# A change to a kernel

A Trainium2 kernel in raw Bass. Each change is traced through the code before it is run; then its result is given, and at the end why.

## The inputs

From the reference program:

~~~python
kernel_name = 'mk_xattn_seq_d2_seqx_r8_d16588'
_drawn_inputs = setup_inputs
def setup_inputs(seed: int=0):
    np.random.seed(seed)
    _w = jnp.asarray
    def _rec_inputs():
        import jax
        import jax.numpy as jnp
        _rk = jax.random.key(seed)
        x = -0.0002928 + 1 * jax.random.normal(jax.random.fold_in(_rk, 1), (8, 100, 128), jnp.float32)
        _lenS = 100 - jax.random.randint(jax.random.fold_in(_rk, 7), (8,), 0, max(1, 100 // 4) + 1, jnp.int32)
        _lenS2 = 1444 - jax.random.randint(jax.random.fold_in(_rk, 8), (8,), 0, max(1, 1444 // 4) + 1, jnp.int32)
        _ctx_1024P = jax.random.normal(jax.random.fold_in(_rk, 11), (8, 16, 128), jnp.float32)
        _ctx_1024c = jax.random.dirichlet(jax.random.fold_in(_rk, 511), 0.3 * jnp.ones((16,), jnp.float32), (8, 1444))
        _ctx_1024t = jnp.einsum('bsk,bkd->bsd', _ctx_1024c, _ctx_1024P)
        _ctx_1024t = _ctx_1024t * jax.lax.rsqrt(jnp.mean(jnp.square(_ctx_1024t)) + 1e-12) * 0.953939
        ctx_1024 = -1.39393e-06 + 0.999914 * (_ctx_1024t + 0.3 * jax.random.normal(jax.random.fold_in(_rk, 611), (8, 1444, 128), jnp.float32))
        return (x, ctx_1024)
    x, ctx_1024 = _rec_inputs()
    def _L0_xattn_setup():
        import jax, jax.numpy as jnp
        import numpy as np
        B, Q, KV = (2, 256, 256)
        D_MODEL = 128
        N_HEADS = 16
        D_KV = 64
        EPS = 1e-06
        key = jax.random.key(seed)
        ks = jax.random.split(key, 7)
        s = 0.02
        return {'hidden_states': jax.random.normal(ks[0], (B, Q, D_MODEL), jnp.float32), 'key_value_states': jax.random.normal(ks[1], (B, KV, D_MODEL), jnp.float32), 'wq': jax.random.normal(ks[2], (D_MODEL, N_HEADS * D_KV), jnp.float32) * s, 'wk': jax.random.normal(ks[3], (D_MODEL, N_HEADS * D_KV), jnp.float32) * s, 'wv': jax.random.normal(ks[4], (D_MODEL, N_HEADS * D_KV), jnp.float32) * s, 'wo': jax.random.normal(ks[5], (N_HEADS * D_KV, D_MODEL), jnp.float32) * s, 'norm_w': jnp.ones((D_MODEL,), jnp.float32)}
    _L0_xattn_all = _L0_xattn_setup()
    _L0_xattn_in = {k: v for k, v in _L0_xattn_all.items() if k in ('wq', 'wk', 'wv', 'wo', 'norm_w')}
    del _L0_xattn_all
    def _L1_xattn_setup():
        import jax, jax.numpy as jnp
        import numpy as np
        B, SR, SF, D = (8, 256, 256, 128)
        key = jax.random.key(seed)
        k1, k2 = jax.random.split(key)
        H_real = jax.random.normal(k1, (B, SR, D), dtype=jnp.float32)
        H_fake = jax.random.normal(k2, (B, SF, D), dtype=jnp.float32)
        return {'H_real': H_real, 'H_fake': H_fake}
    _L1_xattn_all = _L1_xattn_setup()
    _L1_xattn_in = {k: v for k, v in _L1_xattn_all.items() if k in ()}
    del _L1_xattn_all
    return {'x': x, 'ctx_1024': ctx_1024, 'L0_xattn_wq': _L0_xattn_in['wq'], 'L0_xattn_wk': _L0_xattn_in['wk'], 'L0_xattn_wv': _L0_xattn_in['wv'], 'L0_xattn_wo': _L0_xattn_in['wo'], 'L0_xattn_norm_w': _L0_xattn_in['norm_w']}
def setup_inputs(seed=0):
    import zlib
    import numpy as np
    out = dict(_drawn_inputs(seed))
    spreads = {'L0_xattn_norm_w': (1.0, 0.6)}
    factors = {'L0_xattn_wq': 2.854, 'L0_xattn_wk': 2.956}
    for name, (base, spread) in spreads.items():
        noise = np.random.default_rng([zlib.crc32(name.encode()), seed]).standard_normal(out[name].shape)
        drawn = base * np.exp(spread * noise) if base else spread * noise
        out[name] = jnp.asarray(drawn.astype(out[name].dtype))
    for name, factor in factors.items():
        out[name] = (out[name] * factor).astype(out[name].dtype)
    return out
~~~

## The kernel

This version passes the check below. Parts that the changes do not touch are left out, as marked.

~~~python
from contextlib import ExitStack
import concourse.bass as bass
from concourse import mybir
F32 = mybir.dt.float32
F32R = mybir.dt.float32r
ALU = mybir.AluOpType
ACT = mybir.ActivationFunctionType
AX = mybir.AxisListType
EPS = 1e-6
DH = 64
P = 128
QD = 32
def bass_two_cross_attentions(nc, x, ctx_in, wq, wk, wv, wo, norm_w, out):
    B, Q, D = x.shape
    S = ctx_in.shape[1]
    H = wq.shape[1] // DH
    HP = H // 2
# ... lines 18 to 27 stand in the diff
    NG = STEPS // 2
    ODD = ITEMS.index(LATE) // 2
    CHUNKS = [(0, 512), (512, 512), (1024, S - 1024)]
    NC = len(CHUNKS)
    TURN_SLOTS = [(0, 4), (4, 4), (8, 3)]
    DMA_LAG, HI_LAG, LO_LAG, PV_LAG = 3, 4, 5, 7
    TOTAL = STEPS * B + 2 * ODD + PV_LAG + 2
    LAST_LATE = STEPS * B + ITEMS.index(LATE)
    def item_at(step):
        b, s = divmod(step, STEPS)
        if step < 0 or b > B:
            return None
        item = ITEMS[s]
        return item if (1 <= b if item == LATE else b < B) else None
    def rows(item):
        return Q if item == LATE else min(P, R - P * item)
    def quadrants(item):
        return 2 if rows(item) <= 2 * QD else 4
    UPTO = []
    for step in range(STEPS * (B + 1)):
        UPTO.append((UPTO[-1] if UPTO else 0) + (item_at(step) is not None))
    def upto(step):
        return 0 if step < 0 else UPTO[min(step, len(UPTO) - 1)]
    GROUPS = [(b, g) for b in range(B + 1) for g in range(NG)
              if item_at(STEPS * b + 2 * g) is not None or item_at(STEPS * b + 2 * g + 1) is not None]
    def group_at(step, lag):
        b, s = divmod(step - lag, STEPS)
        return ((b, s // 2) if (b, s // 2) in GROUPS else None), s % 2
    def number(group):
        return GROUPS.index(group)
    def tiles(group, piece):
        b, g = group
        there = [t for t in range(2) if item_at(STEPS * b + 2 * g + t) is not None
                 and quadrants(item_at(STEPS * b + 2 * g + t)) > 2 * piece]
        return (there[0], len(there)) if there else None
    PIECES = [(group, piece) for group in GROUPS for piece in range(2) if tiles(group, piece)]
    def pieces_to(group, piece=1):
        return len([k for k in PIECES if k <= (group, piece)])
    def landed_value(group, piece):
        same = [k for k in PIECES if k[1] == piece and number(k[0]) % 2 == number(group) % 2 and k[0] <= group]
        return 16 * 8 * len(same)
    UNITS = []
    for b, g in GROUPS:
        if g != ODD:
            UNITS.append(("pair", b, g))
        else:
            if b >= 1:
                UNITS.append(("late", b - 1, g))
            if b < B:
                UNITS.append(("last", b, g))
    def unit_no(unit):
        return UNITS.index(unit) + 1
    def last_unit_no(group):
        b, g = group
# ... lines 82 to 87 stand in the diff
            return None
        b, g = group
        if g != ODD:
            return ("pair", b, g), half, 2
        unit = ("late", b - 1, g) if half == 0 else ("last", b, g)
        return (unit, 0, 1) if unit in UNITS else None
    def finished_at(step):
        had = product_at(step - 1)
        return had[0] if had is not None and had[1] == had[2] - 1 else None
    OUT_HEADS = {(4, "B"): range(0, 4), (5, "B"): range(4, 8), (6, "B"): range(8, 12), (7, "A"): range(12, 16)}
    OUT_STEP = 7
    ROW_STEP = 8
    FIN_STEP = 4
    CTX_STEPS = [11, 12, 13]
    ODD_PAIRS = {(2, "A"): 0, (3, "A"): 1, (8, "B"): 2, (9, "A"): 3, (10, "A"): 4, (10, "B"): 5}
# ... lines 103 to 110 stand in the diff
        if b == 0:
            if place == "A" and s < HP - 1:
                yield "pair", 0, s + 1
        elif b % 2 == 1:
            if (s, place) in ODD_PAIRS and b + 1 < B:
                yield "pair", b + 1, ODD_PAIRS[s, place]
        elif (s, place) in EVEN_PAIRS and b < B:
            yield "pair", b, EVEN_PAIRS[s, place]
# ... lines 119 to 122 left out
        if (s, place) == (ROW_STEP, "A") and 1 <= b <= B:
            yield "rows", b - 1, 0
        if s in CTX_STEPS and place == "A" and b + 1 < B:
            yield "ctx", b + 1, CTX_STEPS.index(s)
    USES = [use for step in range(TOTAL) for place in "AB" for use in bank_uses(step, place)]
    def use_no(use):
        return USES.index(use) + 1
    HI_USES = [use for use in USES if use[0] in ("pair", "ctx")]
    def hi_no(use):
        return HI_USES.index(use) + 1
# ... lines 133 to 139 stand in the diff
        def sem(name):
            return stack.enter_context(nc.semaphore(name))
        ident = sb("ident", [P, P])
        lo_rows = sb("lo_rows", [P, 1])
        hi_rows = sb("hi_rows", [P, 1])
        norm_col = sb("norm_col", [P, 1])
        x_T = sb("x_T", [P, B * Q])
        xn_T = sb("xn_T", [P, B * Q])
        wqk = sb("wqk", [P, H * D])
        wvo = sb("wvo", [P, H * D])
        q_hi = sb("q_hi", [P, 2, R], F32R)
        q_lo = sb("q_lo", [P, 2, R], F32R)
        ctx_raw = sb("ctx_raw", [P, SLOTS, D])
        c_hi = [sb(f"c_hi{i}", [P, SLOTS, D], F32R) for i in range(2)]
        c_lo = [sb(f"c_lo{i}", [P, FULL, D], F32R) for i in range(2)]
# ... lines 155 to 166 stand in the diff
        x1_hi = sb("x1_hi", [P, Q], F32R)
        x1_lo = sb("x1_lo", [P, Q], F32R)
        x1_rows = sb("x1_rows", [P, D])
        late_T = sb("late_T", [P, Q])
        result = sb("result", [P, D])
        blocks = sb("blocks", [P, 2, 2, 4, SLOTS, QD])
        with ExitStack() as early:
# ... lines 174 to 177 left out
            x_sq = staged("x_sq", [P, B, D])
            wqT = staged("wqT", [P, HP * D])
            wkT = staged("wkT", [P, HP * D])
            x_rows = staged("x_rows", [P, B, D])
            xn_rows = staged("xn_rows", [P, B, D])
            stats = staged("stats", [P, 7, B])
            staged("gap", [P, H * D - 7 * B])
            wv_sb = staged("wv_sb", [P, H * DH])
            wo_sb = staged("wo_sb", [P, HP, D])
            wvT = staged("wvT", [P, HP * D])
        turned_p = sb("turned_p", [P, 5, 8, SLOTS, QD], F32R)
        LO_REGIONS = [0, 1, 3]
        HI_REGIONS = [2, 4]
        def lo_region(group):
            return LO_REGIONS[number(group) % 3]
# ... lines 193 to 197 left out
        ps_o = ps("ps_o", 1)
# ... lines 199 to 212 left out
        consts_ready = sem("consts_ready")
# ... lines 214 to 232 left out
        wvo_ready = sem("wvo_ready")
# ... lines 234 to 241 left out
        exped = sem("exped")
        tail_hi = sem("tail_hi")
        tail_split = sem("tail_split")
        block_turned = sem("block_turned")
        landed = [[sem(f"landed{piece}_{i}") for i in range(2)] for piece in range(2)]
        rounded = sem("rounded")
        remainder = sem("remainder")
        product = sem("product")
# ... lines 250 to 259 stand in the diff
        c_hi_done = sem("c_hi_done")
        c_lo_done = sem("c_lo_done")
        stack_steps = sem("stack_steps")
        tail_masked = sem("tail_masked")
        o_normed = sem("o_normed")
        x1_hi_done = sem("x1_hi_done")
        x1_split = sem("x1_split")
        stored = sem("stored")
        def need(eng, semaphore, value):
            if value > 0:
                eng.wait_ge(semaphore, value)
# ... lines 271 to 274 left out
        def cT_main(cT, c):
            j0, nj = TURN_SLOTS[c]
            return cT[:, 0:MAIN].rearrange("p (b j i) -> p j b i", b=4, i=QD)[:, j0:j0 + nj]
        def ps_main(bank, c):
            return bank[:, 0:P * TURN_SLOTS[c][1]].rearrange("p (j b i) -> p j b i", b=4, i=QD)
        def cT_tail(cT):
            return cT[:, MAIN:S]
        def ps_tail(bank):
            return bank[:, P * TURN_SLOTS[NC - 1][1]:P * TURN_SLOTS[NC - 1][1] + TAIL]
# ... lines 284 to 289 stand in the diff
            def load_ctx(b):
# ... lines 291 to 297 stand in the diff
                half = slice(512 * i, 512 * (i + 1))
                sp.dma_start(wq_sb[:, half], wq[:, half]).then_inc(wq_loaded[i], 16)
                sp.dma_start(wk_sb[:, half], wk[:, half]).then_inc(wk_loaded[i], 16)
                if i == 0:
                    sp.dma_start(norm_col[:, :], norm_w.rearrange("(d a) -> d a", a=1)).then_inc(norm_loaded, 16)
                    sp.wait_ge(consts_begun, 1)
                    load_ctx(0)
            sp.dma_start(wv_sb[:, :], wv).then_inc(wvo_loaded, 16)
            sp.dma_start(wo_sb[:, :, :], wo.rearrange("(g e) d -> e g d", e=P)).then_inc(wvo_loaded, 16)
            def spread(group):
                b, g = group
                n = number(group)
                sp.wait_ge(block_turned, 2 * upto(STEPS * b + 2 * g + 1))
                if n >= 3:
                    sp.wait_ge(product, last_unit_no(GROUPS[n - 3]))
                elif n == 2:
                    sp.wait_ge(wvo_ready, 4)
# ... lines 315 to 360 stand in the diff
                    else:
                        sp.wait_ge(ctx0_turned, NC)
                    sp.wait_ge(c_lo_done, 3 * (b + 1))
                    sp.wait_ge(stack_steps, 3 * (b + 1))
                    load_ctx(b + 1)
                if s == STORE_STEP and b >= 2:
                    sp.wait_ge(bank_read, use_no(("final", b - 2, 0)))
                    sp.dma_start(out[b - 2, :, :], result[0:Q, :]).then_inc(stored, 16)
            sp.wait_ge(bank_read, use_no(("final", B - 1, 0)))
            sp.dma_start(out[B - 1, :, :], result[0:Q, :]).then_inc(stored, 16)
            sp.wait_ge(stored, 16 * B)
        @block.gpsimd
        def _(pool):
            pool.memset(ident[:, :], 0.0).then_inc(ident_begun, 1)
            pool.wait_ge(ident_begun, 1)
            pool.affine_select(out=ident[:, :], in_=ident[:, :], compare_op=ALU.not_equal, fill=1.0,
                               base=0, pattern=[[-1, P]], channel_multiplier=1).then_inc(ident_ready, 1)
            pool.memset(ctx_raw[:, FULL, :], 0.0).then_inc(consts_begun, 1)
            pool.memset(lo_rows[:, :], 1.0).then_inc(consts_begun, 1)
            for i in range(2):
# ... lines 381 to 394 stand in the diff
                pool.tensor_copy(tail_a[:, :].bitcast(F32R), raw).then_inc(stack_steps, 1)
                pool.wait_ge(stack_steps, 3 * b + 1)
                pool.tensor_tensor(dst, raw, tail_a[:, :], ALU.subtract).then_inc(stack_steps, 1)
                pool.wait_ge(stack_steps, 3 * b + 2)
                pool.tensor_scalar(tail_a[:, :], tail_a[:, :], hi_rows[:, 0:1], None, ALU.mult)\
                    .then_inc(tail_masked, 1)
                pool.tensor_scalar(dst, dst.bitcast(F32), lo_rows[:, 0:1], None, ALU.mult)\
                    .then_inc(tail_masked, 1)
                pool.wait_ge(tail_masked, 2 * (b + 1))
                pool.tensor_tensor(dst, tail_a[:, :], dst.bitcast(F32), ALU.add)\
                    .then_inc(stack_steps, 1)
            pool.wait_ge(ctx_loaded, 16 * 4)
            stack_tail(0)
            def split_tail(step):
                item = item_at(step)
                if item is None:
# ... lines 411 to 422 stand in the diff
                    return
                t0, nt = tiles(group, piece)
                def part(region):
                    return turned_p[:, region].rearrange("p (t a) s j -> p t a (s j)", t=2)[
                        :, t0:t0 + nt, 2 * piece:2 * piece + 2, 0:FULL * QD]
# ... lines 428 to 436 stand in the diff
                        pool.wait_ge(product, unit_no(("late", b - 2, ODD)))
                    pool.wait_ge(ctx_loaded, 64 * (b + 1))
                    stack_tail(b)
                if s == ROW_STEP and 1 <= b < B:
                    pool.wait_ge(bank_read, use_no(("out", b - 1, 0)))
                    pool.tensor_copy(x1_hi[:, :], x1_T[:, :]).then_inc(x1_hi_done, 1)
                    pool.wait_ge(x1_hi_done, b)
                    pool.tensor_tensor(x1_lo[:, :], x1_T[:, :], x1_hi[:, :].bitcast(F32),
                                       ALU.subtract).then_inc(x1_split, 1)
        @block.scalar
        def _(act):
            def copy_wqT(half):
                act.wait_ge(wT_turned, 2 * half + 1)
                act.activation(wqT[:, 512 * half:512 * (half + 1)], WEIGHT_BANKS[0], ACT.Copy).then_inc(wqT_copied, 1)
            def copy_wkT(half):
                act.wait_ge(wT_turned, 2 * half + 2)
                act.activation(wkT[:, 512 * half:512 * (half + 1)], WEIGHT_BANKS[1], ACT.Copy).then_inc(wkT_copied, 1)
            def copy_wqk(k):
                i, bank = WQK_BANKS[k]
                act.wait_ge(wqk_made, k + 1)
                act.activation(wqk[:, 512 * i:512 * (i + 1)], bank, ACT.Copy,
# ... lines 458 to 479 left out
            act.activation(of_pair(q_hi, 0), in_bank(PAIR0_BANK), ACT.Copy).then_inc(pair0_hi, 1)
            for i in range(2):
                act.wait_ge(x_turned, i + 1)
                act.activation(x_T[:, 400 * i:400 * (i + 1)], (ps_o, ps_m)[i][:, 0, 0:400], ACT.Copy)\
                    .then_inc(xT_copied, 1)
            def round_bank(step, place):
                b, s = divmod(step, STEPS)
                for use in bank_uses(step, place):
                    what, bb, k = use
                    if what == "pair":
                        act.wait_ge(bank_made, use_no(use))
                        act.activation(of_pair(q_hi, k), in_bank(ps_m[:, 0]), ACT.Copy).then_inc(bank_hi, 1)
                    elif what == "ctx":
                        act.wait_ge(bank_made, use_no(use))
                        t = act.activation(cT_main(cT_hi[bb % 2], k), ps_main(ps_m[:, 0], k), ACT.Copy)
                        if k == NC - 1:
                            t = act.activation(cT_tail(cT_hi[bb % 2]), ps_tail(ps_m[:, 0]), ACT.Copy)
                        t.then_inc(bank_hi, 1)
            def exponential(step):
                item = item_at(step)
                if item is None:
                    return
# ... lines 502 to 510 stand in the diff
                n = number(group)
                t0, nt = tiles(group, piece)
                def part(region):
                    return turned_p[:, region].rearrange("p (t a) s j -> p t (a s j)", t=2)[
                        :, t0:t0 + nt, 2 * RUN * piece:2 * RUN * (piece + 1)]
                act.wait_ge(landed[piece][n % 2], landed_value(group, piece))
                if n >= 2:
                    act.wait_ge(product, last_unit_no(GROUPS[n - 2]))
                act.activation(part(hi_region(group)), part(lo_region(group)).bitcast(F32), ACT.Copy)\
                    .then_inc(rounded, 1)
# ... lines 521 to 529 stand in the diff
                    act.wait_ge(product, unit_no(unit))
                    act.activation(o_part[:, 0:w], ps_o[:, 0, half:half + w], ACT.Copy).then_inc(product_part, 1)
                if step == 0:
                    copy_wqT(1)
                    copy_wkT(1)
                if s == OUT_STEP and b == B:
                    act.wait_ge(bank_read, use_no(("out", B - 1, 0)))
                    act.activation(x1_hi[:, :], x1_T[:, :], ACT.Copy).then_inc(x1_hi_done, 1)
                round_bank(step, "A")
                exponential(step)
                round_bank(step, "B")
# ... lines 541 to 546 stand in the diff
                if s in SPLIT_STEPS and 1 <= b < B:
                    if s == SPLIT_STEPS[0]:
                        act.wait_ge(ctx_loaded, 64 * (b + 1))
                        if b >= 2:
                            act.wait_ge(product, unit_no(("late", b - 2, ODD)))
                    round_ctx(b, SPLIT_STEPS.index(s))
                if step in WVT_STEPS:
                    i = WVT_STEPS[step]
                    act.wait_ge(wvT_turned, i + 1)
                    act.activation(wvT[:, 512 * i:512 * (i + 1)], ps_o[:, 0], ACT.Copy).then_inc(wvT_copied, 1)
                if step in WVO_STEPS:
                    i = WVO_STEPS[step]
                    act.wait_ge(wvo_made, i + 1)
                    act.activation(wvo[:, 512 * i:512 * (i + 1)], ps_o[:, 0], ACT.Copy).then_inc(wvo_ready, 1)
        @block.vector
        def _(dve):
# ... lines 563 to 571 left out
            dve.reciprocal(stats[0:Q, 3, :], stats[0:Q, 2, :]).then_inc(x_newton, 1)
# ... lines 573 to 598 left out
            def read_bank(step, place):
                for use in bank_uses(step, place):
                    what, bb, k = use
# ... lines 602 to 604 left out
                    elif what == "ctx":
                        dve.wait_ge(bank_hi, hi_no(use))
                        hi, lo = cT_hi[bb % 2], cT_lo[bb % 2]
                        t = lo_part(cT_main(lo, k), ps_main(ps_m[:, 0], k), cT_main(hi, k))
                        if k == NC - 1:
                            t = lo_part(cT_tail(lo), ps_tail(ps_m[:, 0]), cT_tail(hi))
                        t.then_inc(bank_read, 1)
                    elif what == "out":
                        dve.wait_ge(bank_made, use_no(use))
                        dve.wait_ge(xT_copied, 2)
                        dve.tensor_tensor(x1_T[:, :], ps_m[:, 0, 0:Q], x_T[:, bb * Q:(bb + 1) * Q],
                                          ALU.add).then_inc(bank_read, 1)
                        if bb == B - 1:
                            dve.wait_ge(x1_hi_done, B)
                            lo_part(x1_lo[:, :], x1_T[:, :], x1_hi[:, :]).then_inc(x1_split, 1)
                    elif what == "rows":
                        dve.wait_ge(bank_made, use_no(use))
                        dve.tensor_copy(x1_rows[0:Q, :], ps_m[0:Q, 0, 0:D]).then_inc(bank_read, 1)
                    elif what == "final":
                        dve.wait_ge(bank_made, use_no(use))
                        dve.wait_ge(late_inverted, bb + 1)
# ... lines 626 to 634 stand in the diff
                what, b, g = unit
                dve_count = unit_no(unit)
                if what == "late":
                    dve.wait_ge(product_part, len([u for u in UNITS[:dve_count] if u[0] != "pair"]))
# ... lines 639 to 652 stand in the diff
                    w = 2 * QD
# ... lines 654 to 661 stand in the diff
                if item is None:
                    return
                m, s = rows(item), step % STEPS
                dve.wait_ge(scored, upto(step))
                dve.tensor_reduce(neg_max[0:m, s:s + 1], score_tile(step, m), AX.X, ALU.max,
                                  negate=True).then_inc(maxed, 1)
            def turn_blocks(step):
                item = item_at(step)
                if item is None:
                    return
                b, s = divmod(step, STEPS)
                group, t = (b, s // 2), s % 2
                n = number(group)
                m = QD * quadrants(item)
                dst = blocks[0:m, n % 2, t, :, :, :].rearrange("p k s j -> p k (s j)")
                if n >= 2:
                    for piece in range(2):
                        if tiles(GROUPS[n - 2], piece) is not None:
                            dve.wait_ge(landed[piece][n % 2], landed_value(GROUPS[n - 2], piece))
                dve.wait_ge(exped, upto(step))
                dve.transpose(dst[:, :, 0:FULL * QD],
                              probs[step % 2][0:m, 0:MAIN].rearrange("p (k n) -> p k n", k=4))\
                    .then_inc(block_turned, 1)
                dve.wait_ge(tail_split, upto(step))
                dve.transpose(dst[:, :, FULL * QD:RUN], tails[step % 2][0:m, :].rearrange("p (k n) -> p k n", k=4))\
# ... lines 687 to 711 stand in the diff
                if unit is not None:
                    take_out(unit)
# ... lines 714 to 726 stand in the diff
            def turn_weights(half):
                for i, (src, loaded) in enumerate(((wq_sb, wq_loaded), (wk_sb, wk_loaded))):
                    pe.wait_ge(loaded[half], 16)
                    if half == 1:
                        pe.wait_ge(ctx0_lo, i + 1)
                    for j in range(4):
                        g = 4 * half + j
                        t = pe.transpose(WEIGHT_BANKS[i][:, P * j:P * (j + 1)], src[:, P * g:P * (g + 1)], ident[:, :])
                    t.then_inc(wT_turned, 1)
            def make_wqk(k):
# ... lines 737 to 739 left out
                for j in range(4):
                    h = 2 * (4 * (i % 2) + j) + i // 2
                    at = slice(DH * (h % 2), DH * (h % 2) + DH)
                    blk = slice(P * (h // 2), P * (h // 2) + P)
                    t = pe.matmul(bank[:, P * j:P * (j + 1)], wqT[at, blk], wkT[at, blk],
# ... lines 745 to 757 left out
            for half in range(2):
                make_wqk(half)
                pe.wait_ge(xn_ready, 4 * (half + 1))
                turn_x(xn_rows, half, xn_turned)
            def turn_ctx(dst, c):
                j0, nj = TURN_SLOTS[c]
# ... lines 764 to 774 left out
            for half in range(2):
                pe.wait_ge(xnT_copied, half + 1)
                turn_x(x_rows, half, x_turned)
            def scores(step):
                item = item_at(step)
# ... lines 780 to 789 left out
                else:
                    even, pair = b - b % 2, -(-(P * item + m) // (2 * Q)) - 1
                    if (even, pair) == (0, 0):
                        pe.wait_ge(pair0_lo, 1)
                    else:
                        pe.wait_ge(bank_read, use_no(("pair", even, pair)))
# ... lines 796 to 801 left out
                for c, (c0, w) in enumerate(CHUNKS):
                    if step == 0:
                        pe.wait_ge(ctx0_lo, c + 1)
                    dst = ps_s[0:m, NC * (step % 2) + c, 0:w]
# ... lines 806 to 811 left out
            def write_bank(step, place):
                b, s = divmod(step, STEPS)
                for use in bank_uses(step, place):
                    what, bb, k = use
                    if what == "pair":
# ... lines 817 to 819 left out
                        make_pair(bb, k, ps_m[:, 0]).then_inc(bank_made, 1)
                    elif what == "ctx":
                        bank_free(use)
                        if k == 0:
                            pe.wait_ge(ctx_loaded, 64 * (bb + 1))
                        turn_ctx(ps_m[:, 0], k).then_inc(bank_made, 1)
                    elif what == "rows":
                        bank_free(use)
                        pe.transpose(ps_m[0:Q, 0, 0:D], x1_T[:, :], ident[:, :]).then_inc(bank_made, 1)
                    elif what == "final":
                        bank_free(use)
                        pe.wait_ge(product_out, unit_no(("late", bb, ODD)) - normed_before(("late", bb, ODD)))
                        pe.transpose(ps_m[0:Q, 0, 0:D], late_T[:, :], ident[:, :]).then_inc(bank_made, 1)
                heads = OUT_HEADS.get((s, place))
                if heads and 1 <= b <= B:
# ... lines 835 to 837 left out
                    pe.wait_ge(o_normed, NG * b if heads[-1] == H - 1 else NG * (b - 1) + NG - 2)
                    for h in heads:
                        t = pe.matmul(ps_m[:, 0, 0:Q], wvo[:, head_cols(h)], o_norm[:, Q * h:Q * (h + 1)],
                                      start=(h == 0), stop=(h == H - 1))
                    if heads[-1] == H - 1:
                        t.then_inc(bank_made, 1)
            def normed_before(unit):
                return len([u for u in UNITS[:unit_no(unit)] if u[0] != "late"])
            def out_waits(unit):
# ... lines 847 to 858 stand in the diff
                had = product_at(step)
                if had is None:
                    return
                unit, part, parts = had
                what, bb, g = unit
                group = (bb + 1, g) if what == "late" else (bb, g)
                cp = bb % 2
                lo, hi = lo_region(group), hi_region(group)
                todo = []
                if what == "pair":
                    dst = ps_o[:, 0, 0:2 * P]
                    for j in range(FULL):
                        todo += [(dst, c_hi[cp][:, j, :], turned_p[:, hi, :, j, :]),
# ... lines 872 to 877 stand in the diff
                    both = ps_o[:, 0, 0:2 * w]
                    own = ps_o[:, 0, 0:w] if hi < lo else ps_o[:, 0, w:2 * w]
                    at, by = min(hi, lo), abs(hi - lo)
                    for j in range(FULL):
# ... lines 882 to 887 stand in the diff
                    out_waits(unit)
# ... lines 889 to 894 stand in the diff
                    t.then_inc(product, 1)
            for step in range(TOTAL):
                scores(step)
                if step == 0:
                    turn_weights(1)
# ... lines 900 to 917 left out
                if step in WVO_STEPS:
# ... lines 919 to 921 left out
                    else:
                        pe.wait_ge(wvo_ready, i)
                    for j in range(4):
                        h = 2 * (4 * (i % 2) + j) + i // 2
                        at = slice(DH * (h % 2), DH * (h % 2) + DH)
# ... lines 927 to 948 left out
~~~

## The check

Each version is built for the chip and then run in the instruction-level simulator with its race detector on. The run must end, and the outputs must be finite and agree with the reference within bounds. A version can fail by a data race, a semaphore race, a deadlock, NaN or inf, wrong values, a read of memory that it has not written, or a refusal by the build. The simulator fills memory that was never written with NaN and refuses most reads of bytes that still belong to an earlier tile. The race detector takes semaphore waits and drains, with what follows from them, as order. Queue order serves between TensorE's matmuls and transposes, except in the row-tile case below; on another engine it does not order a compute instruction's write after an earlier compute instruction's read, whatever the distance. It also counts as data races, when nothing orders them, two engines on one PSUM bank and 32-partition quadrant, reads included; two matmuls from different row tiles of one tiling mode into one bank and quadrant; and two Pool instructions in which different Q7 cores both read or both write the same 16 partitions, the cores being counted from each operand's start partition. A wait on an engine's compute instruction covers its earlier compute instructions. Most reads of SBUF or PSUM bytes last written under another tensor's name are refused, padding included.

## Change 1, to the kernel above

~~~diff
--- before.py
+++ after.py
@@ -18,10 +18,11 @@
     R = H * Q
     FULL = S // P
     TAIL = S - FULL * P
+    TW = TAIL + 1
     MAIN = FULL * P
     SLOTS = FULL + 1
     RUN = SLOTS * QD
-    assert D == P and 3 * TAIL <= P and R % 2 == 0 and B % 2 == 0 and R == 12 * P + 64 and Q > 96
+    assert D == P and 3 * TW <= P and R % 2 == 0 and B % 2 == 0 and R == 12 * P + 64 and Q > 96
     LATE = -1
     ITEMS = [0, 1, 2, 3, 4, 5, 6, 7, 8, 9, LATE, 12, 10, 11]
     STEPS = len(ITEMS)
@@ -82,6 +83,8 @@
         if g != ODD:
             return unit_no(("pair", b, g))
         return unit_no(("last", b, g)) if b < B else unit_no(("late", b - 1, g))
+    def rinv_no(unit):
+        return len([u for u in UNITS[:unit_no(unit)] if u[0] != "late"])
     def product_at(step):
         group, half = group_at(step, PV_LAG)
         if group is None:
@@ -103,8 +106,10 @@
     EVEN_PAIRS = {(0, "A"): 6, (1, "A"): 7}
     SPLIT_STEPS = [4, 5, 6]
     SPLIT_SLOTS = [(0, 4), (4, 8), (8, 11)]
-    STACK_STEP = 5
-    LOAD_STEP = 8
+    LO_STEPS = [5, 6, 7]
+    CTX0_LO_STEPS = [0, 1, 2]
+    STACK_STEP = 8
+    LOAD_STEP = 9
     STORE_STEP = 5
     def bank_uses(step, place):
         b, s = divmod(step, STEPS)
@@ -133,7 +138,6 @@
     def head_cols(h):
         at = (h % 2) * HP + h // 2
         return slice(P * at, P * (at + 1))
-    scratch = nc.dram_tensor("denominator_rows", [B, R], F32).ap()
     with ExitStack() as stack:
         def sb(name, shape, dt=F32):
             return stack.enter_context(nc.sbuf_tensor(name, shape, dt))
@@ -155,12 +159,14 @@
         cT_hi = [sb(f"cT_hi{i}", [P, S], F32R) for i in range(2)]
         cT_lo = [sb(f"cT_lo{i}", [P, S], F32R) for i in range(2)]
         tail_a = sb("tail_a", [P, D])
-        probs = [sb(f"probs{i}", [P, S]) for i in range(2)]
+        probs = [sb(f"probs{i}", [P, S + 1]) for i in range(2)]
         tails = [sb(f"tails{i}", [P, P]) for i in range(2)]
         neg_max = sb("neg_max", [P, STEPS])
         sums = sb("sums", [P, STEPS])
-        rinv = sb("rinv", [P, STEPS])
-        rinv_row = sb("rinv_row", [P, 2, 2 * P])
+        late_rinv = sb("late_rinv", [P, 1])
+        ones_rows = sb("ones_rows", [P, D])
+        rinv_ones = sb("rinv_ones", [P, D], F32R)
+        rinv_b = sb("rinv_b", [P, 2 * P])
         o_part = sb("o_part", [P, P])
         o_norm = sb("o_norm", [P, R])
         x1_T = sb("x1_T", [P, Q])
@@ -250,10 +256,12 @@
         product_part = sem("product_part")
         product_out = sem("product_out")
         narrow_raw = sem("narrow_raw")
+        ones_begun = sem("ones_begun")
+        ones_ready = sem("ones_ready")
+        rinv_made = sem("rinv_made")
+        rinv_copied = sem("rinv_copied")
         inverted = sem("inverted")
         late_inverted = sem("late_inverted")
-        rinv_stored = sem("rinv_stored")
-        rinv_row_loaded = [sem(f"rinv_row_loaded{i}") for i in range(2)]
         bank_made = sem("bank_made")
         bank_hi = sem("bank_hi")
         bank_read = sem("bank_read")
@@ -284,6 +292,15 @@
         def score_tile(step, m):
             at = NC * (step % 2)
             return ps_s[0:m, at:at + NC, :].rearrange("p b n -> p (b n)")[:, 0:S]
+        MOVES = [(a // 2, a, k) for a in range(4) for k in range(4)]
+        ACT_MOVES = [(3, 1), (3, 2), (3, 3)]
+        def move(group, piece, a, k):
+            n = number(group)
+            t0, nt = tiles(group, piece)
+            src = blocks[QD * a:QD * (a + 1), n % 2, t0:t0 + nt, k, :, :]
+            dst = turned_p[QD * k:QD * (k + 1), lo_region(group), :, :, :]\
+                .rearrange("p (t a) s j -> p t a (s j)", t=2)[:, t0:t0 + nt, a, :]
+            return dst.bitcast(F32), src.rearrange("p t s j -> p t (s j)")
         block = stack.enter_context(nc.Block())
         @block.sync
         def _(sp):
@@ -291,7 +308,7 @@
                 main = ctx_in[b:b + 1, 0:MAIN, :].rearrange("a (p j) d -> p (a j) d", j=FULL)
                 sp.dma_start(ctx_raw[:, 0:FULL, :], main).then_inc(ctx_loaded, 16)
                 for k in range(3):
-                    sp.dma_start(ctx_raw[k * TAIL:(k + 1) * TAIL, FULL, :], ctx_in[b, MAIN:S, :])\
+                    sp.dma_start(ctx_raw[k * TW:k * TW + TAIL, FULL, :], ctx_in[b, MAIN:S, :])\
                         .then_inc(ctx_loaded, 16)
             sp.dma_start(x_rows[0:Q, :, :], x.rearrange("b q d -> q b d")).then_inc(x_loaded, 16)
             for i in range(2):
@@ -315,46 +332,14 @@
                 elif n == 0:
                     sp.wait_ge(wqk_ready, 4)
                     sp.wait_ge(xT_copied, 2)
-                for piece in range(2):
-                    if tiles(group, piece) is None:
-                        continue
-                    t0, nt = tiles(group, piece)
-                    for a in (2 * piece, 2 * piece + 1):
-                        for k in range(4):
-                            src = blocks[QD * a:QD * (a + 1), n % 2, t0:t0 + nt, k, :, :]
-                            dst = turned_p[QD * k:QD * (k + 1), lo_region(group), :, :, :]\
-                                .rearrange("p (t a) s j -> p t a (s j)", t=2)[:, t0:t0 + nt, a, :]
-                            sp.dma_start(dst.bitcast(F32), src.rearrange("p t s j -> p t (s j)"))\
-                                .then_inc(landed[piece][n % 2], 16)
-            def store_rinv(b, g):
-                n = NG * b + g
-                r0 = P * ITEMS[2 * g] if g != ODD else P * ITEMS[2 * g + 1]
-                sp.wait_ge(inverted, n + 1)
-                if g != ODD:
-                    sp.dma_start(scratch[b:b + 1, r0:r0 + 2 * P].rearrange("a (t p) -> p (a t)", p=P),
-                                 rinv[:, 2 * g:2 * g + 2],
-                                 allow_slow_non_contiguous=True).then_inc(rinv_stored, 16)
-                else:
-                    sp.dma_start(scratch[b:b + 1, r0:R].rearrange("a p -> p a"),
-                                 rinv[0:R - r0, 2 * g + 1:2 * g + 2],
-                                 allow_slow_non_contiguous=True).then_inc(rinv_stored, 16)
-            def load_rinv(b, g):
-                n = NG * b + g
-                r0 = P * ITEMS[2 * g] if g != ODD else P * ITEMS[2 * g + 1]
-                w = 2 * P if g != ODD else R - r0
-                sp.wait_ge(rinv_stored, 16 * (n + 1))
-                need(sp, o_normed, n - 1)
-                sp.dma_start(rinv_row[:, n % 2, 0:w], scratch[b:b + 1, r0:r0 + w].to_broadcast([P, w]))\
-                    .then_inc(rinv_row_loaded[n % 2], 16)
+                for piece, a, k in MOVES:
+                    if tiles(group, piece) is not None and (a, k) not in ACT_MOVES:
+                        sp.dma_start(*move(group, piece, a, k)).then_inc(landed[piece][n % 2], 16)
             for step in range(TOTAL):
                 b, s = divmod(step, STEPS)
                 group, half = group_at(step, DMA_LAG)
                 if group is not None and half == 0:
-                    if group[0] < B:
-                        store_rinv(*group)
                     spread(group)
-                    if group[0] < B:
-                        load_rinv(*group)
                 if s == LOAD_STEP and b + 1 < B:
                     if b:
                         sp.wait_ge(bank_made, use_no(("ctx", b, NC - 1)))
@@ -381,14 +366,23 @@
                 pool.memset(tails[i][:, :], 0.0).then_inc(consts_begun, 1)
             pool.wait_ge(consts_begun, 4)
             pool.affine_select(out=lo_rows[:, :], in_=lo_rows[:, :], compare_op=ALU.is_ge, fill=0.0,
-                               base=-TAIL, pattern=[[0, 1]], channel_multiplier=1).then_inc(consts_ready, 1)
+                               base=-TW, pattern=[[0, 1]], channel_multiplier=1).then_inc(consts_ready, 1)
             pool.wait_ge(consts_ready, 1)
             pool.affine_select(out=lo_rows[:, :], in_=lo_rows[:, :], compare_op=ALU.is_ge, fill=0.0,
-                               base=2 * TAIL - 1, pattern=[[0, 1]], channel_multiplier=-1).then_inc(consts_ready, 1)
+                               base=2 * TW - 1, pattern=[[0, 1]], channel_multiplier=-1).then_inc(consts_ready, 1)
             pool.wait_ge(consts_ready, 2)
             pool.tensor_scalar(hi_rows[:, :], lo_rows[:, :], -1.0, 1.0, ALU.mult, ALU.add)\
                 .then_inc(consts_ready, 1)
             pool.wait_ge(consts_ready, 3)
+            pool.memset(ones_rows[:, :], 0.0).then_inc(ones_begun, 1)
+            pool.wait_ge(ones_begun, 1)
+            pool.affine_select(out=ones_rows[:, :], in_=ones_rows[:, :], compare_op=ALU.not_equal, fill=1.0,
+                               base=-TAIL, pattern=[[0, D]], channel_multiplier=1).then_inc(ones_begun, 1)
+            pool.wait_ge(ones_begun, 2)
+            pool.affine_select(out=ones_rows[:, :], in_=ones_rows[:, :], compare_op=ALU.not_equal, fill=1.0,
+                               base=-(2 * TW + TAIL), pattern=[[0, D]], channel_multiplier=1).then_inc(ones_begun, 1)
+            pool.wait_ge(ones_begun, 3)
+            pool.tensor_copy(rinv_ones[:, :], ones_rows[:, :]).then_inc(ones_ready, 1)
             def stack_tail(b):
                 raw = ctx_raw[:, FULL, :]
                 dst = c_hi[b % 2][:, FULL, :]
@@ -411,12 +405,12 @@
                     return
                 m, k = rows(item), upto(step)
                 t = tails[step % 2]
-                src = probs[step % 2][0:m, MAIN:S]
-                pool.wait_ge(exped, k)
+                src = probs[step % 2][0:m, MAIN:S + 1]
+                pool.wait_ge(inverted, k)
                 for c in range(2):
-                    pool.tensor_copy(t[0:m, c * TAIL:(c + 1) * TAIL].bitcast(F32R), src).then_inc(tail_hi, 1)
+                    pool.tensor_copy(t[0:m, c * TW:(c + 1) * TW].bitcast(F32R), src).then_inc(tail_hi, 1)
                 pool.wait_ge(tail_hi, 2 * k)
-                pool.tensor_tensor(t[0:m, 2 * TAIL:3 * TAIL].bitcast(F32R), src, t[0:m, 0:TAIL],
+                pool.tensor_tensor(t[0:m, 2 * TW:3 * TW].bitcast(F32R), src, t[0:m, 0:TW],
                                    ALU.subtract).then_inc(tail_split, 1)
             def take_remainder(group, piece):
                 if group is None or tiles(group, piece) is None:
@@ -428,9 +422,18 @@
                 lo, hi = part(lo_region(group)), part(hi_region(group))
                 pool.wait_ge(rounded, pieces_to(group, piece))
                 pool.tensor_tensor(lo, lo.bitcast(F32), hi.bitcast(F32), ALU.subtract).then_inc(remainder, 1)
+            def ctx_lo(b, part):
+                j0, j1 = SPLIT_SLOTS[part]
+                pool.wait_ge(c_hi_done, 3 * b + part + 1)
+                pool.tensor_tensor(c_lo[b % 2][:, j0:j1, :], ctx_raw[:, j0:j1, :],
+                                   c_hi[b % 2][:, j0:j1, :].bitcast(F32), ALU.subtract).then_inc(c_lo_done, 1)
             for step in range(TOTAL):
                 b, s = divmod(step, STEPS)
                 split_tail(step - 1)
+                if step in CTX0_LO_STEPS:
+                    ctx_lo(0, CTX0_LO_STEPS.index(step))
+                if s in LO_STEPS and 1 <= b < B:
+                    ctx_lo(b, LO_STEPS.index(s))
                 take_remainder(*group_at(step, LO_LAG))
                 if s == STACK_STEP and 1 <= b < B:
                     if b >= 2:
@@ -502,9 +505,21 @@
                 m, s = rows(item), step % STEPS
                 act.wait_ge(maxed, upto(step))
                 need(act, block_turned, 2 * upto(step - 2))
-                act.activation(probs[step % 2][0:m, :], score_tile(step, m), ACT.Exp,
+                act.activation(probs[step % 2][0:m, 0:S], score_tile(step, m), ACT.Exp,
                                bias=neg_max[0:m, s:s + 1],
                                accum_out=sums[0:m, s:s + 1]).then_inc(exped, 1)
+            def spread_rest(group, half):
+                if group is None or half == 1 or tiles(group, 1) is None:
+                    return
+                b, g = group
+                n = number(group)
+                act.wait_ge(block_turned, 2 * upto(STEPS * b + 2 * g + 1))
+                if n >= 3:
+                    act.wait_ge(product, last_unit_no(GROUPS[n - 3]))
+                elif n == 2:
+                    act.wait_ge(wvo_ready, 4)
+                for a, k in ACT_MOVES:
+                    act.dma_start(*move(group, 1, a, k)).then_inc(landed[1][n % 2], 16)
             def round_piece(group, piece):
                 if group is None or tiles(group, piece) is None:
                     return
@@ -521,9 +536,17 @@
             def round_ctx(b, part):
                 j0, j1 = SPLIT_SLOTS[part]
                 act.activation(c_hi[b % 2][:, j0:j1, :], ctx_raw[:, j0:j1, :], ACT.Copy).then_inc(c_hi_done, 1)
+            def copy_rinv(unit):
+                w = 2 * P if unit[0] == "pair" else 2 * QD
+                at = 2 * w if unit[0] == "last" else 2 * P
+                act.wait_ge(rinv_made, rinv_no(unit))
+                act.activation(rinv_b[:, 0:w], ps_o[:, 0, at:at + w], ACT.Copy).then_inc(rinv_copied, 1)
             for step in range(TOTAL):
                 b, s = divmod(step, STEPS)
                 unit = finished_at(step)
+                begun = product_at(step - 1)
+                if begun is not None and begun[0][0] != "late" and begun[1] == 0:
+                    copy_rinv(begun[0])
                 if unit is not None and unit[0] != "pair":
                     w = Q if unit[0] == "late" else 2 * QD
                     half = P if unit[0] == "late" else 2 * QD
@@ -541,6 +564,7 @@
                 if step == 0:
                     copy_wqk(2)
                     copy_wqk(3)
+                spread_rest(*group_at(step, DMA_LAG))
                 round_piece(*group_at(step, HI_LAG))
                 if step < 3:
                     round_ctx(0, step)
@@ -626,9 +650,8 @@
                         if bb:
                             dve.wait_ge(stored, 16 * bb)
                             dve.wait_ge(bank_read, use_no(("rows", bb, 0)))
-                        at = ITEMS.index(LATE)
                         dve.scalar_tensor_tensor(out=result[0:Q, :], in0=ps_m[0:Q, 0, 0:D],
-                                                 scalar=rinv[0:Q, at:at + 1],
+                                                 scalar=late_rinv[0:Q, 0:1],
                                                  in1=x1_rows[0:Q, :], op0=ALU.mult, op1=ALU.add)\
                             .then_inc(bank_read, 1)
             def take_out(unit):
@@ -639,14 +662,13 @@
                     dve.tensor_tensor(late_T[:, :], ps_o[:, 0, 0:Q], o_part[:, 0:Q], ALU.add)\
                         .then_inc(product_out, 1)
                     return
-                n = NG * b + g
                 if g == 0 and b:
                     dve.wait_ge(bank_made, use_no(("out", b - 1, 0)))
                 if what == "pair":
                     dve.wait_ge(product, dve_count)
-                    dve.wait_ge(rinv_row_loaded[n % 2], 16 * (n // 2 + 1))
+                    dve.wait_ge(rinv_copied, rinv_no(unit))
                     r0 = P * ITEMS[2 * g]
-                    dve.tensor_tensor(o_norm[:, r0:r0 + 2 * P], ps_o[:, 0, 0:2 * P], rinv_row[:, n % 2, :],
+                    dve.tensor_tensor(o_norm[:, r0:r0 + 2 * P], ps_o[:, 0, 0:2 * P], rinv_b[:, :],
                                       ALU.mult).then_inc(o_normed, 1)
                 else:
                     dve.wait_ge(product_part, len([u for u in UNITS[:dve_count] if u[0] != "pair"]))
@@ -654,8 +676,8 @@
                     dve.tensor_tensor(o_part[:, 0:w], ps_o[:, 0, 0:w], o_part[:, 0:w], ALU.add)\
                         .then_inc(narrow_raw, 1)
                     dve.wait_ge(narrow_raw, b + 1)
-                    dve.wait_ge(rinv_row_loaded[n % 2], 16 * (n // 2 + 1))
-                    dve.tensor_tensor(o_norm[:, R - w:R], o_part[:, 0:w], rinv_row[:, n % 2, 0:w],
+                    dve.wait_ge(rinv_copied, rinv_no(unit))
+                    dve.tensor_tensor(o_norm[:, R - w:R], o_part[:, 0:w], rinv_b[:, 0:w],
                                       ALU.mult).then_inc(o_normed, 1)
             def maximum(step):
                 item = item_at(step)
@@ -687,25 +709,13 @@
                     .then_inc(block_turned, 1)
             def invert(step):
                 item = item_at(step)
-                b, s = divmod(step, STEPS)
-                g = s // 2
                 if item is None:
                     return
+                m, s = rows(item), step % STEPS
+                dve.wait_ge(exped, upto(step))
+                dve.reciprocal(probs[step % 2][0:m, S:S + 1], sums[0:m, s:s + 1]).then_inc(inverted, 1)
                 if item == LATE:
-                    dve.wait_ge(exped, upto(step))
-                    dve.reciprocal(rinv[0:Q, s:s + 1], sums[0:Q, s:s + 1]).then_inc(late_inverted, 1)
-                elif s % 2 == 1 and g != ODD:
-                    dve.wait_ge(exped, upto(step))
-                    dve.reciprocal(rinv[:, s - 1:s + 1], sums[:, s - 1:s + 1]).then_inc(inverted, 1)
-                elif s % 2 == 1:
-                    dve.wait_ge(exped, upto(step))
-                    m = rows(item)
-                    dve.reciprocal(rinv[0:m, s:s + 1], sums[0:m, s:s + 1]).then_inc(inverted, 1)
-            def ctx_lo(b, part):
-                j0, j1 = SPLIT_SLOTS[part]
-                dve.wait_ge(c_hi_done, 3 * b + part + 1)
-                dve.tensor_tensor(c_lo[b % 2][:, j0:j1, :], ctx_raw[:, j0:j1, :],
-                                  c_hi[b % 2][:, j0:j1, :].bitcast(F32), ALU.subtract).then_inc(c_lo_done, 1)
+                    dve.reciprocal(late_rinv[0:m, :], sums[0:m, s:s + 1]).then_inc(late_inverted, 1)
             for step in range(TOTAL):
                 b, s = divmod(step, STEPS)
                 unit = finished_at(step)
@@ -714,13 +724,9 @@
                 maximum(step)
                 read_bank(step, "A")
                 if step:
+                    invert(step - 1)
                     turn_blocks(step - 1)
-                    invert(step - 1)
                 read_bank(step, "B")
-                if step < 3:
-                    ctx_lo(0, step)
-                if s in SPLIT_STEPS and 1 <= b < B:
-                    ctx_lo(b, SPLIT_STEPS.index(s))
         @block.tensor
         def _(pe):
             pe.wait_ge(ident_ready, 1)
@@ -847,12 +853,11 @@
                 i = UNITS.index(unit)
                 if i == 0:
                     pe.wait_ge(wvo_ready, 4)
+                    pe.wait_ge(ones_ready, 1)
                     return
                 had = UNITS[i - 1]
                 if had[0] == "late":
                     pe.wait_ge(product_out, unit_no(had) - normed_before(had))
-                elif had[0] == "last":
-                    pe.wait_ge(narrow_raw, had[1] + 1)
                 else:
                     pe.wait_ge(o_normed, normed_before(had))
             def products(step):
@@ -872,6 +877,7 @@
                                  (dst, c_lo[cp][:, j, :], turned_p[:, hi, :, j, :]),
                                  (dst, c_hi[cp][:, j, :], turned_p[:, lo, :, j, :])]
                     todo.append((dst, c_hi[cp][:, FULL, :], turned_p[:, hi, :, FULL, :]))
+                    rinv = (ps_o[:, 0, 2 * P:4 * P], rinv_ones[:, :], turned_p[:, hi, :, FULL, :])
                 else:
                     t0, nq = (0, 4) if what == "late" else (4, 2)
                     w = QD * nq
@@ -882,6 +888,7 @@
                         todo += [(both, c_hi[cp][:, j, :], turned_p[:, at:at + by + 1:by, t0:t0 + nq, j, :]),
                                  (own, c_lo[cp][:, j, :], turned_p[:, hi, t0:t0 + nq, j, :])]
                     todo.append((own, c_hi[cp][:, FULL, :], turned_p[:, hi, t0:t0 + nq, FULL, :]))
+                    rinv = (ps_o[:, 0, 2 * w:3 * w], rinv_ones[:, :], turned_p[:, hi, t0:t0 + nq, FULL, :])
                 cut = [len(todo) * k // parts for k in range(parts + 1)]
                 if part == 0:
                     pe.wait_ge(remainder, pieces_to(group))
@@ -889,6 +896,8 @@
                     if g == 0:
                         pe.wait_ge(c_lo_done, 3 * (bb + 1))
                         pe.wait_ge(stack_steps, 3 * (bb + 1))
+                    if what != "late":
+                        pe.matmul(*rinv, start=True, stop=True).then_inc(rinv_made, 1)
                 for i in range(cut[part], cut[part + 1]):
                     t = pe.matmul(*todo[i], start=(i == 0), stop=(i == len(todo) - 1))
                 if part == parts - 1:
~~~

### Trace

1. The hunks in order.
 - TW = TAIL+1 and the assert change.
 - `rinv_no` is added. LO_STEPS, CTX0_LO_STEPS, STACK_STEP 8 and LOAD_STEP 9 are set.
 - The DRAM scratch is removed.
 - `probs` gains a column. `late_rinv`, `ones_rows`, `rinv_ones` and `rinv_b` replace `rinv` and `rinv_row`.
 - Semaphores `ones_begun`, `ones_ready`, `rinv_made` and `rinv_copied` replace the rinv DMA ones.
 - `MOVES` and `move` are added, and the context tail load strides by TW.
 - SP `spread` leaves three moves to ACT, and the store and load of rinv go.
 - Pool builds the masks and ones, `split_tail` waits for `inverted`, and `ctx_lo` moves to Pool.
 - ACT gains `spread_rest` and `copy_rinv`.
 - DVE `take_out` and `invert` change, and DVE's `ctx_lo` goes.
 - PE `out_waits` changes, and a `rinv` matmul goes into ps_o.

2. Shapes. S=1444, FULL=11, MAIN=1408, TAIL=36, TW=37, and 3*TW=111 fits in 128. The context copies land on rows 0..35, 37..72 and 74..109. Rows 36, 73 and 110 keep the zeros of `pool.memset(ctx_raw[:, FULL, :], 0.0)`. The mask `lo_rows` is 1 on 37..73. The probability tails put hi in columns 0..36 and 37..73 and lo in 74..110. Column 36 holds hi of 1/sum and column 110 its lo. Columns 111..127 are zero from the memset. The arithmetic of the tail product is unchanged, because the reciprocal meets zero context rows.

3. Ones. `ones_rows` starts at 0 and gets 1 at rows 36 and 2*37+36=110. Its three writes are chained by `ones_begun` 1, 2, 3, and `rinv_ones` is a rounded copy. PE waits `ones_ready` 1 at unit 0. The matmul of `rinv_ones` with slot FULL of the hi region gives rinv_hi + rinv_lo on all 128 partitions. That slot is never reduced by `take_remainder`, which stops at FULL*QD. The values are right.

4. `probs[...][0:m, S:S + 1]`: DVE writes it after `exped`. Pool reads MAIN:S+1 after `pool.wait_ge(inverted, k)`. `invert` now increments once per item, LATE included, so the count equals `upto(step)`. Could the write two steps later overtake Pool's read? DVE passed `tail_split` for the earlier item in `turn_blocks`, so no.

5. Moves. Piece 1 has a=2,3 and k=0..3, eight moves: five on SP and three on ACT, each +16, so 128 as `landed_value` expects. Could group n+2 increment before group n is complete? Both issuers wait on `block_turned` of n+2, and `turn_blocks` for n+2 waits `landed` of n. That is closed. Both issuers also wait `product` of group n-3 before they overwrite its lo region. For n=2 both wait `wvo_ready` 4. For n=0 SP waits `wqk_ready` and `xT_copied`; ACT moves only after its own lines of that phase, and the deciding neighbours are partly left out.

6. Deadlock. At step 2g+3 ACT waits for `block_turned`, which DVE gives in step 2g+2 from exps ACT has already issued. It also waits for the product of group n-3, finished at PE step 2g+2. Neither needs ACT work later than the wait. `copy_rinv` at step t waits for a matmul of PE step t-1. No cycle shows.

7. `rinv_b` has one buffer. ACT overwrites it after `rinv_made` of the next non-late unit. PE gives that only after `out_waits`, which takes `o_normed` of the unit before, or `product_out` of a later DVE instruction. DVE's earlier read is therefore covered.

8. PSUM flags. The rinv matmul writes columns 256..511 of ps_o's single bank (128..191 for "last") with start=True. The product's own start then clears bits but not data, as the Trainium skill's PSUM page states. The rinv data survive, since the product uses columns 0..255 (or 0..127).

9. The same bank across engines. PE runs `pe.matmul(*rinv, start=True, stop=True).then_inc(rinv_made, 1)` and goes straight into `for i in range(cut[part], cut[part + 1])`, with no wait between. ACT runs `act.wait_ge(rinv_made, rinv_no(unit))` and then reads `ps_o[:, 0, at:at + w]`. Does anything keep the read and the product matmuls apart? Their columns are disjoint, but both are in bank 0 of ps_o and cover all four quadrants. The skill's PSUM page says a TensorE write and a ScalarE read of one bank and quadrant collide even at disjoint columns.

10. The first trip by hand. The unit ("pair",0,0) has 11*3+1=34 matmuls. PE step 7 issues rinv and numbers 0..16; PE step 8 issues 17..33 after `scores(8)`. ACT calls `copy_rinv` at the start of step 8, since `product_at(7)` has part 0. The only wait in it is `rinv_made` >= 1, met before matmul 0.
 - Does PE wait for the copy? `rinv_copied` is waited for only by DVE in `take_out`, in the printed lines. Part 1 has no wait of its own.
 - Could a bank exchange order them by chance? In b=0 the pair uses end at s=6 and the ctx uses begin at s=11; rows need b>=1. Neither step 7 nor step 8 has a printed use.
 - Does ACT come after all 34? It waits for `product` only for units that are not pairs, and after this copy.
 So the read is unordered with matmuls 17..33 in particular. In later batches the same holds on most steps. A "last" unit has the same shape: rinv, then the products at once, with ACT free to read on `rinv_made`.

11. Remaining places. Pool's `ctx_lo` uses `c_hi_done` 3b+part+1, and SP's reload waits `c_lo_done` 3(b+1) and `stack_steps`. STACK_STEP 8 on Pool still precedes LOAD_STEP 9, and PE waits both counts at g=0. `late_rinv` is read by "final" after `late_inverted`. Dropping the `narrow_raw` wait leaves `o_normed`, which is stronger.

12. Weighing. Values, counts and lifetimes hold. The read of ps_o by ACT beside PE's accumulation in the same bank is unordered from the first unit on, on every schedule. It should be reported as a PSUM bank conflict before any output is compared.

Verdict before the run: it fails with a data race (chance of passing: 6 in 100).

### Result

The version failed with a data race.

~~~text
PsumBankConflict: PSUM bank conflict (core 0): Activation READ(ps_o) and the earlier PE WRITE(ps_o) both use PSUM bank 6, partitions 0-31, and nothing orders them: the earlier instruction is PE instruction #207 and engine Activation is only synchronized with PE instructions through #173.
Prior Instruction I-5070 :  PE Matmult out=[dt.float32@ps_o_set:[[512, 128], [1, 256]]] in=[dt.float32r@turned_p_set+6400:[[15360, 128], [384, 8], [1, 32]], dt.float32r@c_hi0_set+1024:[[1536, 128], [1, 128]]] start_tensor_calc=False stop_tensor_calc=False tile_size=(128, 128) tile_position=(0, 0) 
Current Instruction I-2065 : ACT Activation wait:S[rinv_made]>=1 out=[dt.float32@rinv_b_set:[[256, 128], [1, 256]]] in=[dt.float32@ps_o_set+256:[[512, 128], [1, 256]], 0, 1, 0] func=ActivationFunctionType.Copy  update:S[rinv_copied]++1
~~~

## Trying a fix

Steps 9 and 10 found it: ACT's `rinv_made` read of `ps_o` at column 256 meets PE's accumulating write to columns 0..255 of bank 6. ACT is synchronized only through PE #173, but the write is #207, 34 later: the last of the 34 products. Separately, step 11 missed a cycle: PE's g=0 product at s=7 needs `stack_steps`, but `STACK_STEP = 8` runs after `inverted` of s=7, which needs `maximum(8)` and PE's later `scores(8)`.

~~~diff
--- before.py
+++ after.py
@@ -109,5 +109,5 @@
     LO_STEPS = [5, 6, 7]
     CTX0_LO_STEPS = [0, 1, 2]
-    STACK_STEP = 8
+    STACK_STEP = 7
     LOAD_STEP = 9
     STORE_STEP = 5
@@ -259,5 +259,4 @@
         ones_begun = sem("ones_begun")
         ones_ready = sem("ones_ready")
-        rinv_made = sem("rinv_made")
         rinv_copied = sem("rinv_copied")
         inverted = sem("inverted")
@@ -540,12 +539,11 @@
                 w = 2 * P if unit[0] == "pair" else 2 * QD
                 at = 2 * w if unit[0] == "last" else 2 * P
-                act.wait_ge(rinv_made, rinv_no(unit))
+                act.wait_ge(product, unit_no(unit))
                 act.activation(rinv_b[:, 0:w], ps_o[:, 0, at:at + w], ACT.Copy).then_inc(rinv_copied, 1)
             for step in range(TOTAL):
                 b, s = divmod(step, STEPS)
                 unit = finished_at(step)
-                begun = product_at(step - 1)
-                if begun is not None and begun[0][0] != "late" and begun[1] == 0:
-                    copy_rinv(begun[0])
+                if unit is not None and unit[0] != "late":
+                    copy_rinv(unit)
                 if unit is not None and unit[0] != "pair":
                     w = Q if unit[0] == "late" else 2 * QD
@@ -897,9 +895,9 @@
                         pe.wait_ge(c_lo_done, 3 * (bb + 1))
                         pe.wait_ge(stack_steps, 3 * (bb + 1))
-                    if what != "late":
-                        pe.matmul(*rinv, start=True, stop=True).then_inc(rinv_made, 1)
                 for i in range(cut[part], cut[part + 1]):
                     t = pe.matmul(*todo[i], start=(i == 0), stop=(i == len(todo) - 1))
                 if part == parts - 1:
+                    if what != "late":
+                        t = pe.matmul(*rinv, start=True, stop=True)
                     t.then_inc(product, 1)
             for step in range(TOTAL):
~~~

The reciprocal matmul now ends the unit and carries `product`, so ACT reads after every write; `rinv_copied` precedes DVE's read, and `o_normed` holds back the next unit. Its start flag clears bits, not finished sums. A PE wait on `rinv_copied` would instead deadlock a "last" unit, because ACT's `round_piece` waits for that product first. Stacking at s=7 likely relies on PE writing bank A before its products. Left-out PE lines and later batches remain the main risk. Chance of passing: 80 in 100.

The patched version passed the check.

The run confirms that no PSUM conflict or deadlock is left in the simulator; the patched version was not run on a chip. It cures the fault and gives up the overlap of ACT's copy with the products. "The last of the 34 products" is false: `c_hi0_set+1024` with `stop_tensor_calc=False` is slot 8, number 24 of 0 to 33. The cycle behind `STACK_STEP = 7` guesses at left-out PE lines; no run tested that hunk alone.

## Why change 1 failed

The deciding rule, that two engines on one bank and quadrant must be ordered, reads included, comes from the check. Before the change the reciprocals came through SBUF in `rinv_row`, and the printed reads of ps_o during the batches' products came after `product` or `product_part`.

A chip would be harmed too. The Trainium skill's PSUM page says a TensorE write beside a ScalarE read in one bank and quadrant raises `PSUM_COLLISION` and that such reads mostly return wrong data.

The trace in hindsight. The forecast was right; steps 9 and 10 decided it.
Step 10, "waits for `product` only for units that are not pairs", is false: `round_piece` and `spread_rest` also wait for it, pairs included, but later in the ACT step than the copy.
Step 6 is likely false in "No cycle shows". Step 11 is right that `STACK_STEP` 8 precedes `LOAD_STEP` 9, but it did not ask whether the stacking comes early enough for the PE: at step 22 Pool stacks after `split_tail(21)`, which needs `scores(22)`, while the PE's product at step 21 awaits `stack_steps` 6. The call of `products` is left out, and no run showed this deadlock. The patched version has `STACK_STEP = 7`. Step 5 rested on left-out lines for group 0.

To carry over. When a second result is put into a PSUM bank that matmuls are still filling, check that the read on another engine is ordered against every matmul into that bank and quadrant, not merely the one whose columns it reads: either the reader waits for that matmul, or the matmul waits for the read.
